# A change to a kernel

A Trainium2 kernel in Tile. Each change is traced through the code before it is run; then its result is given, and at the end why.

## The inputs

From the reference program:

~~~python
kernel_name = 'mk_flamingo_gated_d1_seqx_r4_4e5f4d'
~~~

The reference program's inputs, by name, type and shape:

~~~text
x: float32 [8, 256, 512]
ctx_2048: float32 [8, 256, 512]
mask_BxS2_bk0: bool [8, 256]
g_xattn: float32 [1]
g_ffn: float32 [1]
L0_ffn_w_router: float32 [8, 512]
L0_ffn_w_gate: float32 [8, 192, 512]
L0_ffn_w_up: float32 [8, 192, 512]
L0_ffn_w_down: float32 [8, 512, 192]
~~~

## The kernel

This version passes the check below.

~~~python
import math
from contextlib import ExitStack
import concourse.bass as bass
import concourse.tile as tile
from concourse import mybir
from concourse.masks import make_identity
from concourse._compat import with_exitstack
FP = mybir.dt.float32
I32 = mybir.dt.int32
U32 = mybir.dt.uint32
AF = mybir.ActivationFunctionType
ALU = mybir.AluOpType
AX = mybir.AxisListType
PSUM = bass.MemoryType.PSUM
DRAM = bass.MemoryType.DRAM
PE, DVE, ACT, POOL, SP = (getattr(mybir.EngineType, n) for n in ("PE", "DVE", "Activation", "Pool", "SP"))
P = 128
B, S, D, M = 8, 256, 512, 256
E, I = 8, 192
T = B * S
TT = S // P
NT = T // P
HC = D // P
MC = M // P
IH = I // 2
NQ = 2 * NT + E - 1
EPS = 1e-5
SC = 1.0 / math.sqrt(D)
BIG = 1e30
@with_exitstack
def gated_xattn_moe(ctx: ExitStack, tc: tile.TileContext, x, ctxn, ctxT, mask, g_x, g_f, wr, wgu, wd, out):
    nc = tc.nc
    const = ctx.enter_context(tc.tile_pool(name="const", bufs=1))
    wp = ctx.enter_context(tc.tile_pool(name="w", bufs=1))
    xp = ctx.enter_context(tc.tile_pool(name="x", bufs=NT))
    cp = ctx.enter_context(tc.tile_pool(name="ctx", bufs=3))
    wk = ctx.enter_context(tc.tile_pool(name="work", bufs=1))
    sm_ = ctx.enter_context(tc.tile_pool(name="small", bufs=4))
    rt = ctx.enter_context(tc.tile_pool(name="route", bufs=1))
    ps = ctx.enter_context(tc.tile_pool(name="ps", bufs=8, space=PSUM))
    dr = ctx.enter_context(tc.tile_pool(name="dr", bufs=1, space=DRAM))
    def row(shape, name):
        return wk.tile(shape, FP, tag="row", bufs=10, name=name)
    def half(shape, name):
        return wk.tile(shape, FP, tag="half", bufs=8, name=name)
    def bank(shape, name):
        return ps.tile(shape, FP, tag="ps", name=name)
    ident = const.tile([P, P], FP, name="ident")
    make_identity(nc, ident)
    ones = const.tile([P, P], FP, name="ones")
    nc.gpsimd.memset(ones, 1.0)
    below = const.tile([P, P], FP, name="below")
    nc.gpsimd.affine_select(out=below, in_=ones, pattern=[[1, P]], compare_op=ALU.is_gt, fill=0.0,
                            base=0, channel_multiplier=-1)
    col = const.tile([P, P], FP, name="col")
    nc.gpsimd.iota(col, pattern=[[1, P]], base=0, channel_multiplier=0, allow_small_or_imprecise_dtypes=True)
    tok = const.tile([P, NT], FP, name="tok")
    nc.gpsimd.iota(tok, pattern=[[P, NT]], base=0, channel_multiplier=1, allow_small_or_imprecise_dtypes=True)
    cnt = const.tile([P, NT], FP, name="cnt")
    nc.gpsimd.iota(cnt, pattern=[[P, NT]], base=0, channel_multiplier=0, allow_small_or_imprecise_dtypes=True)
    keep = const.tile([P, E, NT], FP, name="keep")
    nc.gpsimd.memset(keep, 1.0)
    nc.gpsimd.memset(keep[:, :, 0:1], 0.0)
    mhalf = const.tile([P, 1], FP, name="mhalf")
    nc.gpsimd.memset(mhalf, -0.5)
    xs, cs = [], []
    for b in range(B):
        for t in range(TT):
            xt = xp.tile([P, D], FP, tag="xt", name=f"x_{b}_{t}")
            xs.append(xt)
    def load_batch(b):
        for t in range(TT):
            r = b * S + t * P
            nc.sync.dma_start(out=xs[b * TT + t], in_=x[r:r + P, :])
        mk = cp.tile([P, M], mask.dtype, tag="mk", name=f"mk_{b}")
        nc.sync.dma_start(out=mk, in_=mask[b:b + 1, :].broadcast_to([P, M]))
        cT = cp.tile([P, HC, M], FP, tag="cT", name=f"cT_{b}")
        nc.sync.dma_start(out=cT, in_=ctxT[b])
        cn = cp.tile([P, MC, D], FP, tag="cn", name=f"cn_{b}")
        nc.sync.dma_start(out=cn, in_=ctxn[b].rearrange("(c p) d -> p c d", p=P))
        cs.append((mk, cT, cn))
    load_batch(0)
    gates = const.tile([P, 2], FP, name="gates")
    nc.sync.dma_start(out=gates[:, 0:1], in_=g_x.unsqueeze(0).broadcast_to([P, 1]))
    nc.sync.dma_start(out=gates[:, 1:2], in_=g_f.unsqueeze(0).broadcast_to([P, 1]))
    tg = const.tile([P, 2], FP, name="tg")
    nc.scalar.activation(tg, gates, AF.Tanh)
    hg = const.tile([P, 1], FP, name="hg")
    nc.vector.tensor_scalar(hg, tg[:, 1:2], 0.5, None, ALU.mult)
    wr_sb = wp.tile([P, HC, E], FP, name="wr_sb")
    nc.sync.dma_start(out=wr_sb, in_=wr)
    load_batch(1)
    load_batch(2)
    wgu_sb = wp.tile([P, HC, E * 2 * I], FP, name="wgu_sb")
    wd_sb = wp.tile([IH, 2, E * D], FP, name="wd_sb")
    def load_expert(e):
        nc.sync.dma_start(out=wgu_sb[:, :, e * 2 * I:(e + 1) * 2 * I], in_=wgu[:, :, e * 2 * I:(e + 1) * 2 * I])
        nc.sync.dma_start(out=wd_sb[:, :, e * D:(e + 1) * D], in_=wd[:, :, e * D:(e + 1) * D])
    xn_d = dr.tile([T, D], FP, name="xn_d")
    y_d = dr.tile([NQ * P, D], FP, name="y_d")
    lg = rt.tile([P, NT, E], FP, name="lg")
    mx = rt.tile([P, NT, 8], FP, name="mx")
    ix = rt.tile([P, NT, 8], U32, name="ix")
    KEEP = {}
    def stats(src, nm):
        st = sm_.tile([P, 6], FP, tag="st", name=f"st_{nm}")
        nc.vector.bn_stats(st, src)
        mv = sm_.tile([P, 2], FP, tag="mv", name=f"mv_{nm}")
        nc.vector.bn_aggr(mv, st)
        rs = sm_.tile([P, 1], FP, tag="rs", name=f"rs_{nm}")
        nc.vector.tensor_scalar(mv[:, 1:2], mv[:, 1:2], EPS, None, ALU.add)
        nc.gpsimd.tensor_tensor(rs, mv[:, 1:2], mhalf, ALU.pow)
        return mv, rs
    def turned(src, nm, n=P):
        pt = bank([P, HC, n], f"pt_{nm}")
        for c in range(HC):
            nc.tensor.transpose(pt[:, c, :], src[:, c * P:(c + 1) * P], ident)
        dst = wk.tile([P, HC, n], FP, tag="xT", bufs=4, name=f"xT_{nm}")
        nc.scalar.copy(dst, pt)
        return dst
    def batch_head(b):
        mk = cs[b][0]
        neg = half([P, M], f"neg_{b}")
        nc.vector.tensor_scalar(neg, mk, -1.0, BIG, ALU.add, ALU.mult)
        vg = sm_.tile([P, 1], FP, tag="vg", name=f"vg_{b}")
        nc.vector.tensor_reduce(vg, mk, AX.X, ALU.max)
        nc.vector.tensor_mul(vg, vg, tg[:, 0:1])
        KEEP["neg", b], KEEP["vg", b] = neg, vg
    def a_stats(i):
        KEEP["mva", i], KEEP["rsa", i] = stats(xs[i], f"a{i}")
    def a_norm(i):
        mv, rs = KEEP.pop(("mva", i)), KEEP.pop(("rsa", i))
        nb = sm_.tile([P, 1], FP, tag="nb", name=f"nb_{i}")
        nc.vector.scalar_tensor_tensor(nb, mv[:, 0:1], -1.0, rs, ALU.mult, ALU.mult)
        y = row([P, D], f"xa_{i}")
        nc.scalar.activation(y, xs[i], AF.Identity, bias=nb, scale=rs)
        KEEP["xa", i] = y
    def a_turn(i):
        KEEP["xaT", i] = turned(KEEP.pop(("xa", i)), f"a{i}")
    def a_scores(i):
        xT, cT = KEEP.pop(("xaT", i)), cs[i // TT][1]
        psc = bank([P, M], f"psc_{i}")
        for c in range(HC):
            nc.tensor.matmul(psc, lhsT=xT[:, c, :], rhs=cT[:, c, :], start=(c == 0), stop=(c == HC - 1))
        sc = half([P, M], f"sc_{i}")
        nmx = sm_.tile([P, 1], FP, tag="nmx", name=f"nmx_{i}")
        nc.vector.tensor_tensor_reduce(sc, psc, KEEP["neg", i // TT], -SC, BIG, ALU.add, ALU.min, nmx)
        pr = half([P, M], f"pr_{i}")
        den = sm_.tile([P, 1], FP, tag="den", name=f"den_{i}")
        nc.scalar.activation(pr, sc, AF.Exp, bias=nmx, scale=-1.0, accum_out=den)
        r = sm_.tile([P, 1], FP, tag="r", name=f"r_{i}")
        KEEP["pr", i], KEEP["r", i], KEEP["den", i] = pr, r, den
    def a_probs(i):
        pr = KEEP.pop(("pr", i))
        ppt = bank([P, MC, P], f"ppt_{i}")
        for c in range(MC):
            nc.tensor.transpose(ppt[:, c, :], pr[:, c * P:(c + 1) * P], ident)
        prT = half([P, MC, P], f"prT_{i}")
        nc.scalar.copy(prT, ppt)
        r, den = KEEP["r", i], KEEP.pop(("den", i))
        nc.vector.reciprocal(r, den)
        nc.vector.tensor_mul(r, r, KEEP["vg", i // TT])
        KEEP["prT", i] = prT
    def a_values(i):
        prT, cn = KEEP.pop(("prT", i)), cs[i // TT][2]
        pav = bank([P, D], f"pav_{i}")
        for c in range(MC):
            nc.tensor.matmul(pav, lhsT=prT[:, c, :], rhs=cn[:, c, :], start=(c == 0), stop=(c == MC - 1))
        nc.vector.scalar_tensor_tensor(xs[i], pav, KEEP.pop(("r", i)), xs[i], ALU.mult, ALU.add)
        KEEP["mvf", i], KEEP["rsf", i] = stats(xs[i], f"f{i}")
    def f_norm(i):
        mv, rs = KEEP.pop(("mvf", i)), KEEP.pop(("rsf", i))
        y = row([P, D], f"xf_{i}")
        nc.vector.tensor_scalar(y, xs[i], mv[:, 0:1], rs, ALU.subtract, ALU.mult)
        nc.gpsimd.dma_start(out=xn_d[i * P:(i + 1) * P, :], in_=y)
        KEEP["xf", i] = y
    def f_turn(i):
        KEEP["xfT", i] = turned(KEEP.pop(("xf", i)), f"f{i}")
    def f_logits(i):
        xT = KEEP.pop(("xfT", i))
        plg = bank([P, E], f"plg_{i}")
        for c in range(HC):
            nc.tensor.matmul(plg, lhsT=xT[:, c, :], rhs=wr_sb[:, c, :], start=(c == 0), stop=(c == HC - 1))
        nc.vector.tensor_copy(lg[:, i, :], plg)
        nc.vector.max(mx[:, i, :], lg[:, i, :])
        nc.vector.max_index(ix[:, i, :], mx[:, i, :], lg[:, i, :])
    def on(f, i):
        if 0 <= i < NT:
            f(i)
    with tc.manual_schedule(engines={PE, DVE, ACT, POOL, SP}):
        a_stats(0)
        batch_head(0)
        a_stats(1)
        a_norm(0)
        for s in range(NT + 5):
            on(a_stats, s + 2)
            on(a_turn, s)
            on(a_norm, s + 1)
            on(f_logits, s - 4)
            on(a_probs, s - 2)
            if s % TT == 0 and 0 < s < NT:
                batch_head(s // TT)
            on(a_scores, s - 1)
            on(a_values, s - 2)
            on(f_turn, s - 3)
            on(f_norm, s - 2)
            if s % TT == 1 and s // TT + 3 < B:
                load_batch(s // TT + 3)
            if 3 <= s < 3 + E:
                load_expert(s - 3)
    K2 = 2 * NT
    ixf = rt.tile([P, NT, 2], FP, name="ixf")
    nc.vector.tensor_copy(ixf, ix[:, :, 0:2])
    ex = rt.tile([P, NT], FP, name="ex")
    nc.vector.tensor_sub(ex, mx[:, :, 1], mx[:, :, 0])
    nc.scalar.activation(ex, ex, AF.Exp)
    w12 = rt.tile([P, 2, NT], FP, name="w12")
    one = rt.tile([P, NT], FP, name="one")
    nc.vector.tensor_scalar(one, ex, 1.0, None, ALU.add)
    nc.vector.reciprocal(one, one)
    nc.vector.tensor_scalar(w12[:, 0, :], one, hg, None, ALU.mult)
    nc.vector.tensor_mul(w12[:, 1, :], ex, w12[:, 0, :])
    m1 = rt.tile([P, E, NT], FP, name="m1")
    m2 = rt.tile([P, E, NT], FP, name="m2")
    both = rt.tile([P, E, NT], FP, name="both")
    ecol = col[:, 0:E].unsqueeze(2).broadcast_to([P, E, NT])
    for m, k in ((m1, 0), (m2, 1)):
        nc.vector.tensor_tensor(m, ecol, ixf[:, :, k].unsqueeze(1).broadcast_to([P, E, NT]), ALU.is_equal)
    nc.vector.tensor_add(both, m1, m2)
    ppx = bank([P, E, NT], "ppx")
    nc.tensor.matmul(ppx, lhsT=below, rhs=both, start=True, stop=True)
    ptt = bank([P, E, NT], "ptt")
    nc.tensor.matmul(ptt, lhsT=ones, rhs=both, start=True, stop=True)
    tot = rt.tile([P, E, NT], FP, name="tot")
    nc.vector.tensor_copy(tot, ptt)
    inc = rt.tile([P, E, NT], FP, name="inc")
    nc.vector.tensor_tensor_scan(inc.rearrange("p e t -> p (e t)"), keep.rearrange("p e t -> p (e t)"),
                                 tot.rearrange("p e t -> p (e t)"), 0.0, ALU.mult, ALU.add)
    rank = rt.tile([P, E, NT], FP, name="rank")
    nc.vector.tensor_sub(rank, inc, tot)
    nc.vector.tensor_add(rank, rank, ppx)
    more = rt.tile([P, E, NT], FP, name="more")
    nc.vector.tensor_tensor(more, inc[:, :, NT - 1:NT].broadcast_to([P, E, NT]),
                            cnt.unsqueeze(1).broadcast_to([P, E, NT]), ALU.is_gt)
    nti = rt.tile([P, E], FP, name="nti")
    nc.vector.tensor_reduce(nti, more, AX.X, ALU.add)
    end = rt.tile([P, E], FP, name="end")
    nc.vector.tensor_tensor_scan(end, ones[:, 0:E], nti, 0.0, ALU.mult, ALU.add)
    base = rt.tile([P, E], FP, name="base")
    nc.vector.tensor_sub(base, end, nti)
    nc.vector.scalar_tensor_tensor(rank, base.unsqueeze(2).broadcast_to([P, E, NT]), float(P), rank, ALU.mult, ALU.add)
    pos = rt.tile([P, 2, NT], FP, name="pos")
    for k, m in enumerate((m1, m2)):
        nc.vector.tensor_mul(m, m, rank)
        nc.vector.tensor_reduce(pos[:, k, :], m.rearrange("p e t -> p t e"), AX.X, ALU.add)
    posi = rt.tile([P, 2, NT], I32, name="posi")
    nc.vector.tensor_copy(posi, pos)
    qr_i = rt.tile([P, 2, K2], I32, name="qr_i")
    flat = posi.rearrange("p k t -> p (k t)")
    nc.vector.tensor_scalar(qr_i[:, 0, :], flat, 7, None, ALU.arith_shift_right)
    nc.vector.tensor_scalar(qr_i[:, 1, :], flat, P - 1, None, ALU.bitwise_and)
    qr = rt.tile([P, 2, K2], FP, name="qr")
    nc.vector.tensor_copy(qr, qr_i)
    later = rt.tile([1, NQ, E - 1], FP, name="later")
    nc.vector.tensor_tensor(later, col[0:1, 0:NQ].unsqueeze(2).broadcast_to([1, NQ, E - 1]),
                            end[0:1, 0:E - 1].unsqueeze(1).broadcast_to([1, NQ, E - 1]), ALU.is_ge)
    eq = rt.tile([1, NQ], FP, name="eq")
    nc.vector.tensor_reduce(eq, later, AX.X, ALU.add)
    eqi = rt.tile([1, NQ], I32, name="eqi")
    nc.vector.tensor_copy(eqi, eq)
    val = rt.tile([P, K2, 2, NQ], FP, name="val")
    at_q = rt.tile([P, K2, NQ], FP, name="at_q")
    nc.vector.tensor_tensor(at_q, col[:, 0:NQ].unsqueeze(1).broadcast_to([P, K2, NQ]),
                            qr[:, 0, :].unsqueeze(2).broadcast_to([P, K2, NQ]), ALU.is_equal)
    for k in range(2):
        nc.vector.tensor_tensor(val[:, k * NT:(k + 1) * NT, 0, :], at_q[:, k * NT:(k + 1) * NT, :],
                                tok.unsqueeze(2).broadcast_to([P, NT, NQ]), ALU.mult)
    nc.vector.tensor_tensor(val[:, :, 1, :], at_q,
                            w12.rearrange("p k t -> p (k t)").unsqueeze(2).broadcast_to([P, K2, NQ]), ALU.mult)
    plist = bank([P, 2 * NQ], "plist")
    CH = 8
    for c in range(K2 // CH):
        at_r = rt.tile([P, CH, P], FP, tag="at_r", bufs=2, name=f"at_r_{c}")
        nc.vector.tensor_tensor(at_r, col.unsqueeze(1).broadcast_to([P, CH, P]),
                                qr[:, 1, c * CH:(c + 1) * CH].unsqueeze(2).broadcast_to([P, CH, P]), ALU.is_equal)
        for j in range(CH):
            k = c * CH + j
            nc.tensor.matmul(plist, lhsT=at_r[:, j, :], rhs=val[:, k].rearrange("p a q -> p (a q)"),
                             start=(k == 0), stop=(k == K2 - 1))
    ids = rt.tile([P, NQ], U32, name="ids")
    nc.vector.tensor_copy(ids, plist[:, 0:NQ])
    wq = rt.tile([P, NQ], FP, name="wq")
    nc.vector.tensor_copy(wq, plist[:, NQ:2 * NQ])
    xgT, gu, hh = {}, {}, {}
    ex_q = {}
    def gather(q):
        xg = row([P, D], f"xg_{q}")
        nc.gpsimd.indirect_dma_start(out=xg, out_offset=None, in_=xn_d[:, :],
                                     in_offset=bass.IndirectOffsetOnAxis(ap=ids[:, q:q + 1], axis=0))
        return xg
    def turn(q):
        xgT[q] = turned(xg[q], f"g{q}")
    def gate_up(q):
        v = nc.values_load(eqi[0:1, q:q + 1], engines=[PE], min_val=0, max_val=E - 1,
                           skip_runtime_bounds_check_because="a sum of seven comparisons")
        ex_q[q] = v
        pgu = bank([P, 2 * I], f"pgu_{q}")
        for c in range(HC):
            nc.tensor.matmul(pgu, lhsT=xgT[q][:, c, :], rhs=wgu_sb[:, c, bass.ds(v * (2 * I), 2 * I)],
                             start=(c == 0), stop=(c == HC - 1))
        th = half([P, I], f"th_{q}")
        nc.scalar.activation(th, pgu[:, 0:I], AF.Tanh, scale=0.5)
        nc.vector.scalar_tensor_tensor(th, th, 1.0, pgu[:, 0:I], ALU.add, ALU.mult)
        h = half([P, I], f"h_{q}")
        nc.vector.tensor_mul(h, th, pgu[:, I:2 * I])
        hh[q] = h
    hTs = {}
    def flip(q):
        pht = bank([IH, 2, P], f"pht_{q}")
        for k in range(2):
            nc.tensor.transpose(pht[:, k, :], hh[q][:, k * IH:(k + 1) * IH], ident)
        hT = half([IH, 2, P], f"hT_{q}")
        nc.vector.tensor_copy(hT, pht)
        hTs[q] = hT
    def down(q):
        hT = hTs[q]
        py = bank([P, D], f"py_{q}")
        for k in range(2):
            nc.tensor.matmul(py, lhsT=hT[:, k, :], rhs=wd_sb[:, k, bass.ds(ex_q[q] * D, D)],
                             start=(k == 0), stop=(k == 1))
        y = row([P, D], f"y_{q}")
        nc.scalar.activation(y, py, AF.Copy, scale=wq[:, q:q + 1])
        nc.sync.dma_start(out=y_d[q * P:(q + 1) * P, :], in_=y)
    AHEAD = 4
    xg = [gather(q) for q in range(AHEAD)]
    with tc.manual_schedule(engines={PE, DVE, ACT, POOL}):
        turn(0)
        turn(1)
        for q in range(NQ + 2):
            if q + AHEAD < NQ:
                xg.append(gather(q + AHEAD))
            if q < NQ:
                gate_up(q)
            if 1 <= q <= NQ:
                flip(q - 1)
            if q + 2 < NQ:
                turn(q + 2)
            if q >= 2:
                down(q - 2)
    for g in range(NT):
        yy = []
        for k in range(2):
            yg = row([P, D], f"yg_{g}_{k}")
            nc.gpsimd.indirect_dma_start(out=yg, out_offset=None, in_=y_d[:, :],
                                         in_offset=bass.IndirectOffsetOnAxis(ap=posi[:, k, g:g + 1].bitcast(U32), axis=0))
            yy.append(yg)
        for yg in yy:
            nc.vector.tensor_add(xs[g], xs[g], yg)
        nc.sync.dma_start(out=out[g * P:(g + 1) * P, :], in_=xs[g])
def kernel(x, ctx_2048, mask_BxS2_bk0, g_xattn, g_ffn, L0_ffn_w_router, L0_ffn_w_gate, L0_ffn_w_up, L0_ffn_w_down):
    import numpy as np
    import concourse.bacc as bacc
    from concourse.bass_utils import run_bass_kernel_spmd
    x, ctxn, mask, g_x, g_f, wr, wg, wu, wd = (np.asarray(a) for a in (
        x, ctx_2048, mask_BxS2_bk0, g_xattn, g_ffn, L0_ffn_w_router, L0_ffn_w_gate, L0_ffn_w_up, L0_ffn_w_down))
    c = np.ascontiguousarray
    wgu = np.concatenate([wg, wu], axis=1)
    arrays = {
        "x": c(x.reshape(T, D)),
        "ctxn": c(ctxn),
        "ctxT": c(ctxn.reshape(B, M, HC, P).transpose(0, 3, 2, 1)),
        "mask": c(mask),
        "g_x": c(g_x),
        "g_f": c(g_f),
        "wr": c(wr.reshape(E, HC, P).transpose(2, 1, 0)),
        "wgu": c(wgu.reshape(E * 2 * I, HC, P).transpose(2, 1, 0)),
        "wd": c(wd.reshape(E, D, 2, IH).transpose(3, 2, 0, 1).reshape(IH, 2, E * D)),
    }
    nc = bacc.Bacc("TRN2", target_bir_lowering=False, num_devices=1)
    args = [nc.dram_tensor(k, a.shape, mybir.dt.from_np(a.dtype), kind="ExternalInput").ap() for k, a in arrays.items()]
    args.append(nc.dram_tensor("out", (T, D), FP, kind="ExternalOutput").ap())
    with tile.TileContext(nc) as tc:
        gated_xattn_moe(tc, *args)
    r = run_bass_kernel_spmd(nc, [arrays], core_ids=[0])
    return r.results[0]["out"].reshape(B, S, D)
~~~

## The check

Each version is built for the chip and then run in the instruction-level simulator with its race detector on. The run must end, and the outputs must be finite and agree with the reference within bounds. A version can fail by a data race, a semaphore race, a deadlock, NaN or inf, wrong values, a read of memory that it has not written, or a refusal by the build. The simulator fills memory that was never written with NaN and refuses most reads of bytes that still belong to an earlier tile. Tile gives a tile its slot at its first write; tiles of one tag take their slots in the order in which the code first writes them, while other ready work may be reordered; a deadlock over slots is found when the kernel is built. The race detector takes semaphore waits and drains, with what follows from them, as order. Queue order serves between TensorE's matmuls and transposes, except in the row-tile case below; on another engine it does not order a compute instruction's write after an earlier compute instruction's read, whatever the distance. It also counts as data races, when nothing orders them, two engines on one PSUM bank and 32-partition quadrant, reads included; two matmuls from different row tiles of one tiling mode into one bank and quadrant; and two Pool instructions in which different Q7 cores both read or both write the same 16 partitions, the cores being counted from each operand's start partition. A wait on an engine's compute instruction covers its earlier compute instructions. Most reads of SBUF or PSUM bytes last written under another tensor's name are refused, padding included.

## Change 1, to the kernel above

~~~diff
--- before.py
+++ after.py
@@ -23,7 +23,13 @@
 HC = D // P
 MC = M // P
 IH = I // 2
-NQ = 2 * NT + E - 1
+EJ = E + 1
+NL = 2 * EJ
+LT = T // P
+NQ = NT + E - 1
+Q2 = 32
+NS = Q2 + NQ
+N0 = NT + 3
 EPS = 1e-5
 SC = 1.0 / math.sqrt(D)
 BIG = 1e30
@@ -39,30 +45,56 @@
     rt = ctx.enter_context(tc.tile_pool(name="route", bufs=1))
     ps = ctx.enter_context(tc.tile_pool(name="ps", bufs=8, space=PSUM))
     dr = ctx.enter_context(tc.tile_pool(name="dr", bufs=1, space=DRAM))
+    apart = []
+    def make(pool, size, tag, bufs, shape, name):
+        if not apart:
+            return pool.tile(shape, FP, tag=tag, bufs=bufs, name=name)
+        key = "bank" if tag == "ps" else name.split("_")[0]
+        if key not in apart[0]:
+            apart[0][key] = pool.tile([P, size], FP, tag=tag, bufs=bufs, name=name)
+        n = math.prod(shape[1:])
+        v = apart[0][key][0:shape[0], 0:n]
+        return v if len(shape) == 2 else v.rearrange("p (a b) -> p a b", a=shape[1])
     def row(shape, name):
-        return wk.tile(shape, FP, tag="row", bufs=10, name=name)
+        return make(wk, 512, "row", 10, shape, name)
     def half(shape, name):
-        return wk.tile(shape, FP, tag="half", bufs=8, name=name)
+        return make(wk, 256, "half", 8, shape, name)
+    def chunks(shape, name):
+        return make(wk, 512, "xT", 4, shape, name)
     def bank(shape, name):
-        return ps.tile(shape, FP, tag="ps", name=name)
+        return make(ps, 512, "ps", 8, shape, name)
     ident = const.tile([P, P], FP, name="ident")
     make_identity(nc, ident)
     ones = const.tile([P, P], FP, name="ones")
     nc.gpsimd.memset(ones, 1.0)
+    mhalf = const.tile([P, 1], FP, name="mhalf")
+    nc.gpsimd.memset(mhalf, -0.5)
+    warm = const.tile([P, 1], FP, name="warm")
+    nc.scalar.activation(warm, mhalf, AF.Exp)
     below = const.tile([P, P], FP, name="below")
     nc.gpsimd.affine_select(out=below, in_=ones, pattern=[[1, P]], compare_op=ALU.is_gt, fill=0.0,
                             base=0, channel_multiplier=-1)
-    col = const.tile([P, P], FP, name="col")
-    nc.gpsimd.iota(col, pattern=[[1, P]], base=0, channel_multiplier=0, allow_small_or_imprecise_dtypes=True)
-    tok = const.tile([P, NT], FP, name="tok")
-    nc.gpsimd.iota(tok, pattern=[[P, NT]], base=0, channel_multiplier=1, allow_small_or_imprecise_dtypes=True)
-    cnt = const.tile([P, NT], FP, name="cnt")
-    nc.gpsimd.iota(cnt, pattern=[[P, NT]], base=0, channel_multiplier=0, allow_small_or_imprecise_dtypes=True)
-    keep = const.tile([P, E, NT], FP, name="keep")
+    rest = const.tile([P, P], FP, name="rest")
+    nc.gpsimd.affine_select(out=rest, in_=ones, pattern=[[-1, P]], compare_op=ALU.is_ge, fill=0.0,
+                            base=0, channel_multiplier=1)
+    ecol = const.tile([P, 2, EJ], FP, name="ecol")
+    nc.gpsimd.iota(ecol, pattern=[[0, 2], [1, EJ]], base=0, channel_multiplier=0, allow_small_or_imprecise_dtypes=True)
+    lbase = const.tile([1, NL], FP, name="lbase")
+    nc.gpsimd.iota(lbase, pattern=[[T, NL]], base=0, channel_multiplier=0, allow_small_or_imprecise_dtypes=True)
+    ltile = const.tile([P, NL], FP, name="ltile")
+    nc.gpsimd.iota(ltile, pattern=[[-LT, NL]], base=0, channel_multiplier=0, allow_small_or_imprecise_dtypes=True)
+    nc.gpsimd.tensor_scalar(ltile[:, E:EJ], ltile[:, E:EJ], float(Q2), None, ALU.add)
+    keep = const.tile([P, NL], FP, name="keep")
     nc.gpsimd.memset(keep, 1.0)
-    nc.gpsimd.memset(keep[:, :, 0:1], 0.0)
-    mhalf = const.tile([P, 1], FP, name="mhalf")
-    nc.gpsimd.memset(mhalf, -0.5)
+    nc.gpsimd.memset(keep[:, E:EJ], 0.0)
+    qv = const.tile([P, 1], FP, name="qv")
+    nc.gpsimd.iota(qv, pattern=[[0, 1]], base=0, channel_multiplier=1, allow_small_or_imprecise_dtypes=True)
+    iw = const.tile([P, NT, 2, 2], FP, name="iw")
+    nc.gpsimd.iota(iw[:, :, :, 0], pattern=[[P, NT], [0, 2]], base=0, channel_multiplier=1,
+                   allow_small_or_imprecise_dtypes=True)
+    none = const.tile([P, NL * LT, 2], FP, name="none")
+    nc.gpsimd.memset(none, 0.0)
+    nc.gpsimd.memset(none[:, :, 0:1], float(T))
     xs, cs = [], []
     for b in range(B):
         for t in range(TT):
@@ -84,9 +116,7 @@
     nc.sync.dma_start(out=gates[:, 0:1], in_=g_x.unsqueeze(0).broadcast_to([P, 1]))
     nc.sync.dma_start(out=gates[:, 1:2], in_=g_f.unsqueeze(0).broadcast_to([P, 1]))
     tg = const.tile([P, 2], FP, name="tg")
-    nc.scalar.activation(tg, gates, AF.Tanh)
     hg = const.tile([P, 1], FP, name="hg")
-    nc.vector.tensor_scalar(hg, tg[:, 1:2], 0.5, None, ALU.mult)
     wr_sb = wp.tile([P, HC, E], FP, name="wr_sb")
     nc.sync.dma_start(out=wr_sb, in_=wr)
     load_batch(1)
@@ -96,11 +126,17 @@
     def load_expert(e):
         nc.sync.dma_start(out=wgu_sb[:, :, e * 2 * I:(e + 1) * 2 * I], in_=wgu[:, :, e * 2 * I:(e + 1) * 2 * I])
         nc.sync.dma_start(out=wd_sb[:, :, e * D:(e + 1) * D], in_=wd[:, :, e * D:(e + 1) * D])
-    xn_d = dr.tile([T, D], FP, name="xn_d")
-    y_d = dr.tile([NQ * P, D], FP, name="y_d")
-    lg = rt.tile([P, NT, E], FP, name="lg")
+    xn_d = dr.tile([T + 1, D], FP, name="xn_d")
+    x2_d = dr.tile([T + 1, D], FP, name="x2_d")
+    acc_d = dr.tile([T + 1, D], FP, name="acc_d")
+    list_d = dr.tile([NL * T, 2], FP, name="list_d")
+    nc.gpsimd.dma_start(out=list_d.rearrange("(p r) c -> p r c", p=P), in_=none)
+    for d in (xn_d, x2_d, acc_d):
+        nc.gpsimd.dma_start(out=d[T:T + 1, :], in_=none[0:1].rearrange("p r c -> p (r c)")[:, 0:D])
     mx = rt.tile([P, NT, 8], FP, name="mx")
     ix = rt.tile([P, NT, 8], U32, name="ix")
+    rank = bank([P, NL], "rank")
+    nc.tensor.matmul(rank, lhsT=ones[0:1, :], rhs=lbase, start=True, stop=True)
     KEEP = {}
     def stats(src, nm):
         st = sm_.tile([P, 6], FP, tag="st", name=f"st_{nm}")
@@ -115,7 +151,7 @@
         pt = bank([P, HC, n], f"pt_{nm}")
         for c in range(HC):
             nc.tensor.transpose(pt[:, c, :], src[:, c * P:(c + 1) * P], ident)
-        dst = wk.tile([P, HC, n], FP, tag="xT", bufs=4, name=f"xT_{nm}")
+        dst = chunks([P, HC, n], f"xT_{nm}")
         nc.scalar.copy(dst, pt)
         return dst
     def batch_head(b):
@@ -124,7 +160,6 @@
         nc.vector.tensor_scalar(neg, mk, -1.0, BIG, ALU.add, ALU.mult)
         vg = sm_.tile([P, 1], FP, tag="vg", name=f"vg_{b}")
         nc.vector.tensor_reduce(vg, mk, AX.X, ALU.max)
-        nc.vector.tensor_mul(vg, vg, tg[:, 0:1])
         KEEP["neg", b], KEEP["vg", b] = neg, vg
     def a_stats(i):
         KEEP["mva", i], KEEP["rsa", i] = stats(xs[i], f"a{i}")
@@ -159,7 +194,7 @@
         nc.scalar.copy(prT, ppt)
         r, den = KEEP["r", i], KEEP.pop(("den", i))
         nc.vector.reciprocal(r, den)
-        nc.vector.tensor_mul(r, r, KEEP["vg", i // TT])
+        nc.vector.tensor_scalar(r, r, KEEP["vg", i // TT], tg[:, 0:1], ALU.mult, ALU.mult)
         KEEP["prT", i] = prT
     def a_values(i):
         prT, cn = KEEP.pop(("prT", i)), cs[i // TT][2]
@@ -172,7 +207,8 @@
         mv, rs = KEEP.pop(("mvf", i)), KEEP.pop(("rsf", i))
         y = row([P, D], f"xf_{i}")
         nc.vector.tensor_scalar(y, xs[i], mv[:, 0:1], rs, ALU.subtract, ALU.mult)
-        nc.gpsimd.dma_start(out=xn_d[i * P:(i + 1) * P, :], in_=y)
+        nc.sync.dma_start(out=x2_d[i * P:(i + 1) * P, :], in_=xs[i])
+        nc.sync.dma_start(out=xn_d[i * P:(i + 1) * P, :], in_=y)
         KEEP["xf", i] = y
     def f_turn(i):
         KEEP["xfT", i] = turned(KEEP.pop(("xf", i)), f"f{i}")
@@ -181,9 +217,48 @@
         plg = bank([P, E], f"plg_{i}")
         for c in range(HC):
             nc.tensor.matmul(plg, lhsT=xT[:, c, :], rhs=wr_sb[:, c, :], start=(c == 0), stop=(c == HC - 1))
-        nc.vector.tensor_copy(lg[:, i, :], plg)
-        nc.vector.max(mx[:, i, :], lg[:, i, :])
-        nc.vector.max_index(ix[:, i, :], mx[:, i, :], lg[:, i, :])
+        KEEP["plg", i] = plg
+    def f_choose(i):
+        plg = KEEP.pop(("plg", i))
+        nc.vector.max(mx[:, i, :], plg)
+        nc.vector.max_index(ix[:, i, :], mx[:, i, :], plg)
+        m = sm_.tile([P, 2, EJ], FP, tag="m", name=f"m_{i}")
+        nc.vector.tensor_tensor(m, ecol, ix[:, i, 0:2].unsqueeze(2).broadcast_to([P, 2, EJ]), ALU.is_equal)
+        KEEP["m", i] = m
+        if i % TT == TT - 1:
+            weights(i - TT + 1, i + 1)
+    def weights(lo, hi):
+        n = hi - lo
+        d = sm_.tile([P, n], FP, tag="d", name=f"d_{lo}")
+        nc.vector.tensor_sub(d, mx[:, lo:hi, 1], mx[:, lo:hi, 0])
+        nc.scalar.activation(d, d, AF.Exp)
+        o = sm_.tile([P, n], FP, tag="o", name=f"o_{lo}")
+        nc.vector.tensor_scalar(o, d, 1.0, None, ALU.add)
+        nc.vector.reciprocal(o, o)
+        nc.vector.tensor_scalar(iw[:, lo:hi, 0, 1], o, hg, None, ALU.mult)
+        nc.vector.tensor_mul(iw[:, lo:hi, 1, 1], d, iw[:, lo:hi, 0, 1])
+    def f_rank(i):
+        m = KEEP["m", i].rearrange("p k e -> p (k e)")
+        nc.tensor.matmul(rank, lhsT=below, rhs=m, start=False, stop=True, skip_group_check=True)
+        at = sm_.tile([P, 2, EJ], FP, tag="at", name=f"at_{i}")
+        nc.vector.tensor_mul(at, KEEP["m", i], rank.rearrange("p (k e) -> p k e", k=2))
+        pos = sm_.tile([P, 2], U32, tag="pos", name=f"pos_{i}")
+        with nc.allow_low_precision(reason="whole numbers under 2 ** 16"):
+            nc.vector.tensor_reduce(pos, at, AX.X, ALU.add)
+        nc.tensor.matmul(rank, lhsT=rest, rhs=KEEP.pop(("m", i)).rearrange("p k e -> p (k e)"), start=False, stop=True, skip_group_check=True)
+        KEEP["pos", i] = pos
+    def f_list(i):
+        pos = KEEP.pop(("pos", i))
+        for k in range(2):
+            free(nc.gpsimd.indirect_dma_start(
+                out=list_d[:, :], out_offset=bass.IndirectOffsetOnAxis(ap=pos[:, k:k + 1], axis=0),
+                in_=iw[:, i, k, :], in_offset=None), "list")
+    spacer = const.tile([1, 1], FP, name="spacer")
+    def free(inst, group):
+        nc.gpsimd.memset(spacer, 0.0)
+        inst = inst.ins
+        tc.declare_no_dep(inst, group=group, reason="other rows")
+        tc.add_to_no_dep_group(group, inst)
     def on(f, i):
         if 0 <= i < NT:
             f(i)
@@ -192,171 +267,158 @@
         batch_head(0)
         a_stats(1)
         a_norm(0)
-        for s in range(NT + 5):
+        for s in range(NT + 6):
             on(a_stats, s + 2)
             on(a_turn, s)
             on(a_norm, s + 1)
+            if s == 1:
+                nc.scalar.activation(tg, gates, AF.Tanh)
+                nc.vector.tensor_scalar(hg, tg[:, 1:2], 0.5, None, ALU.mult)
             on(f_logits, s - 4)
+            on(f_rank, s - 5)
             on(a_probs, s - 2)
             if s % TT == 0 and 0 < s < NT:
                 batch_head(s // TT)
             on(a_scores, s - 1)
+            on(f_choose, s - 4)
             on(a_values, s - 2)
             on(f_turn, s - 3)
             on(f_norm, s - 2)
+            on(f_list, s - 5)
             if s % TT == 1 and s // TT + 3 < B:
                 load_batch(s // TT + 3)
             if 3 <= s < 3 + E:
                 load_expert(s - 3)
-    K2 = 2 * NT
-    ixf = rt.tile([P, NT, 2], FP, name="ixf")
-    nc.vector.tensor_copy(ixf, ix[:, :, 0:2])
-    ex = rt.tile([P, NT], FP, name="ex")
-    nc.vector.tensor_sub(ex, mx[:, :, 1], mx[:, :, 0])
-    nc.scalar.activation(ex, ex, AF.Exp)
-    w12 = rt.tile([P, 2, NT], FP, name="w12")
-    one = rt.tile([P, NT], FP, name="one")
-    nc.vector.tensor_scalar(one, ex, 1.0, None, ALU.add)
-    nc.vector.reciprocal(one, one)
-    nc.vector.tensor_scalar(w12[:, 0, :], one, hg, None, ALU.mult)
-    nc.vector.tensor_mul(w12[:, 1, :], ex, w12[:, 0, :])
-    m1 = rt.tile([P, E, NT], FP, name="m1")
-    m2 = rt.tile([P, E, NT], FP, name="m2")
-    both = rt.tile([P, E, NT], FP, name="both")
-    ecol = col[:, 0:E].unsqueeze(2).broadcast_to([P, E, NT])
-    for m, k in ((m1, 0), (m2, 1)):
-        nc.vector.tensor_tensor(m, ecol, ixf[:, :, k].unsqueeze(1).broadcast_to([P, E, NT]), ALU.is_equal)
-    nc.vector.tensor_add(both, m1, m2)
-    ppx = bank([P, E, NT], "ppx")
-    nc.tensor.matmul(ppx, lhsT=below, rhs=both, start=True, stop=True)
-    ptt = bank([P, E, NT], "ptt")
-    nc.tensor.matmul(ptt, lhsT=ones, rhs=both, start=True, stop=True)
-    tot = rt.tile([P, E, NT], FP, name="tot")
-    nc.vector.tensor_copy(tot, ptt)
-    inc = rt.tile([P, E, NT], FP, name="inc")
-    nc.vector.tensor_tensor_scan(inc.rearrange("p e t -> p (e t)"), keep.rearrange("p e t -> p (e t)"),
-                                 tot.rearrange("p e t -> p (e t)"), 0.0, ALU.mult, ALU.add)
-    rank = rt.tile([P, E, NT], FP, name="rank")
-    nc.vector.tensor_sub(rank, inc, tot)
-    nc.vector.tensor_add(rank, rank, ppx)
-    more = rt.tile([P, E, NT], FP, name="more")
-    nc.vector.tensor_tensor(more, inc[:, :, NT - 1:NT].broadcast_to([P, E, NT]),
-                            cnt.unsqueeze(1).broadcast_to([P, E, NT]), ALU.is_gt)
-    nti = rt.tile([P, E], FP, name="nti")
-    nc.vector.tensor_reduce(nti, more, AX.X, ALU.add)
-    end = rt.tile([P, E], FP, name="end")
-    nc.vector.tensor_tensor_scan(end, ones[:, 0:E], nti, 0.0, ALU.mult, ALU.add)
-    base = rt.tile([P, E], FP, name="base")
-    nc.vector.tensor_sub(base, end, nti)
-    nc.vector.scalar_tensor_tensor(rank, base.unsqueeze(2).broadcast_to([P, E, NT]), float(P), rank, ALU.mult, ALU.add)
-    pos = rt.tile([P, 2, NT], FP, name="pos")
-    for k, m in enumerate((m1, m2)):
-        nc.vector.tensor_mul(m, m, rank)
-        nc.vector.tensor_reduce(pos[:, k, :], m.rearrange("p e t -> p t e"), AX.X, ALU.add)
-    posi = rt.tile([P, 2, NT], I32, name="posi")
-    nc.vector.tensor_copy(posi, pos)
-    qr_i = rt.tile([P, 2, K2], I32, name="qr_i")
-    flat = posi.rearrange("p k t -> p (k t)")
-    nc.vector.tensor_scalar(qr_i[:, 0, :], flat, 7, None, ALU.arith_shift_right)
-    nc.vector.tensor_scalar(qr_i[:, 1, :], flat, P - 1, None, ALU.bitwise_and)
-    qr = rt.tile([P, 2, K2], FP, name="qr")
-    nc.vector.tensor_copy(qr, qr_i)
-    later = rt.tile([1, NQ, E - 1], FP, name="later")
-    nc.vector.tensor_tensor(later, col[0:1, 0:NQ].unsqueeze(2).broadcast_to([1, NQ, E - 1]),
-                            end[0:1, 0:E - 1].unsqueeze(1).broadcast_to([1, NQ, E - 1]), ALU.is_ge)
-    eq = rt.tile([1, NQ], FP, name="eq")
-    nc.vector.tensor_reduce(eq, later, AX.X, ALU.add)
-    eqi = rt.tile([1, NQ], I32, name="eqi")
-    nc.vector.tensor_copy(eqi, eq)
-    val = rt.tile([P, K2, 2, NQ], FP, name="val")
-    at_q = rt.tile([P, K2, NQ], FP, name="at_q")
-    nc.vector.tensor_tensor(at_q, col[:, 0:NQ].unsqueeze(1).broadcast_to([P, K2, NQ]),
-                            qr[:, 0, :].unsqueeze(2).broadcast_to([P, K2, NQ]), ALU.is_equal)
-    for k in range(2):
-        nc.vector.tensor_tensor(val[:, k * NT:(k + 1) * NT, 0, :], at_q[:, k * NT:(k + 1) * NT, :],
-                                tok.unsqueeze(2).broadcast_to([P, NT, NQ]), ALU.mult)
-    nc.vector.tensor_tensor(val[:, :, 1, :], at_q,
-                            w12.rearrange("p k t -> p (k t)").unsqueeze(2).broadcast_to([P, K2, NQ]), ALU.mult)
-    plist = bank([P, 2 * NQ], "plist")
-    CH = 8
-    for c in range(K2 // CH):
-        at_r = rt.tile([P, CH, P], FP, tag="at_r", bufs=2, name=f"at_r_{c}")
-        nc.vector.tensor_tensor(at_r, col.unsqueeze(1).broadcast_to([P, CH, P]),
-                                qr[:, 1, c * CH:(c + 1) * CH].unsqueeze(2).broadcast_to([P, CH, P]), ALU.is_equal)
-        for j in range(CH):
-            k = c * CH + j
-            nc.tensor.matmul(plist, lhsT=at_r[:, j, :], rhs=val[:, k].rearrange("p a q -> p (a q)"),
-                             start=(k == 0), stop=(k == K2 - 1))
-    ids = rt.tile([P, NQ], U32, name="ids")
-    nc.vector.tensor_copy(ids, plist[:, 0:NQ])
-    wq = rt.tile([P, NQ], FP, name="wq")
-    nc.vector.tensor_copy(wq, plist[:, NQ:2 * NQ])
-    xgT, gu, hh = {}, {}, {}
-    ex_q = {}
-    def gather(q):
-        xg = row([P, D], f"xg_{q}")
-        nc.gpsimd.indirect_dma_start(out=xg, out_offset=None, in_=xn_d[:, :],
+        u = rt.tile([P, NL], I32, name="u")
+        nc.vector.tensor_scalar(u, rank, float(P - 1), None, ALU.add)
+        nc.vector.tensor_scalar(u, u, 7, None, ALU.arith_shift_right)
+        nti = rt.tile([P, NL], FP, name="nti")
+        nc.vector.tensor_tensor(nti, u, ltile, ALU.add)
+        end = rt.tile([P, NL], FP, name="end")
+        nc.vector.tensor_tensor_scan(end, keep, nti, 0.0, ALU.mult, ALU.add)
+        past = rt.tile([P, NL - 1], FP, name="past")
+        nc.vector.tensor_scalar(past, end[:, 0:NL - 1], qv, None, ALU.is_le)
+        j = rt.tile([P, 1], FP, name="j")
+        nc.vector.tensor_reduce(j, past, AX.X, ALU.add)
+        begin = rt.tile([P, 1], FP, name="begin")
+        nc.vector.tensor_tensor_reduce(past, past, end[:, 0:NL - 1], 1.0, 0.0, ALU.mult, ALU.max, begin)
+        at = rt.tile([P, 1], FP, name="at")
+        nc.vector.tensor_scalar(at, j, float(LT), qv, ALU.mult, ALU.add)
+        src = rt.tile([P, 1], U32, name="src")
+        nc.vector.tensor_sub(src, at, begin)
+        lists = rt.tile([NS, P, 2], FP, name="lists")
+        nc.gpsimd.indirect_dma_start(out=lists.rearrange("q r c -> q (r c)"), out_offset=None,
+                                     in_=list_d.rearrange("(q r) c -> q (r c)", r=P),
+                                     in_offset=bass.IndirectOffsetOnAxis(ap=src[0:NS, :], axis=0))
+        pj = bank([1, NS], "pj")
+        nc.tensor.transpose(pj, j[0:NS, :], ident[0:NS, 0:NS])
+        eqi = rt.tile([1, NS], I32, name="eqi")
+        nc.vector.tensor_scalar(eqi[:, 0:Q2], pj[:, 0:Q2], float(E - 1), None, ALU.min)
+        nc.vector.tensor_scalar(eqi[:, Q2:NS], pj[:, Q2:NS], float(EJ), float(E - 1), ALU.subtract, ALU.min)
+        nt_i = rt.tile([1, 2], I32, name="nt_i")
+        nc.vector.tensor_copy(nt_i[:, 0:1], end[0:1, E - 1:E])
+        nc.vector.tensor_scalar(nt_i[:, 1:2], end[0:1, NL - 1:NL], float(Q2), None, ALU.subtract)
+        pid = bank([P, 2, NS], "pid")
+        for c in range(2):
+            nc.tensor.transpose(pid[:, c, :], lists[:, :, c], ident[0:NS, 0:NS])
+        ids = rt.tile([P, NS], U32, name="ids")
+        nc.vector.tensor_copy(ids, pid[:, 0, :])
+        wq = rt.tile([P, NS], FP, name="wq")
+        nc.vector.tensor_copy(wq, pid[:, 1, :])
+    def gather(src, q, name):
+        g = row([P, D], f"{name}_{q}")
+        nc.gpsimd.indirect_dma_start(out=g, out_offset=None, in_=src[:, :],
                                      in_offset=bass.IndirectOffsetOnAxis(ap=ids[:, q:q + 1], axis=0))
-        return xg
+        KEEP[name, q] = g
+    def scatter(dst, q, z, group):
+        free(nc.gpsimd.indirect_dma_start(out=dst, out_offset=bass.IndirectOffsetOnAxis(ap=ids[:, q:q + 1], axis=0),
+                                          in_=z, in_offset=None, bounds_check=T - 1, oob_is_err=False), group)
     def turn(q):
-        xgT[q] = turned(xg[q], f"g{q}")
+        KEEP["xgT", q] = turned(KEEP.pop(("xg", q)), f"g{q}")
     def gate_up(q):
         v = nc.values_load(eqi[0:1, q:q + 1], engines=[PE], min_val=0, max_val=E - 1,
-                           skip_runtime_bounds_check_because="a sum of seven comparisons")
-        ex_q[q] = v
+                           skip_runtime_bounds_check_because="a count of comparisons, at most E - 1")
+        KEEP["v", q] = v
+        xgT = KEEP.pop(("xgT", q))
         pgu = bank([P, 2 * I], f"pgu_{q}")
         for c in range(HC):
-            nc.tensor.matmul(pgu, lhsT=xgT[q][:, c, :], rhs=wgu_sb[:, c, bass.ds(v * (2 * I), 2 * I)],
+            nc.tensor.matmul(pgu, lhsT=xgT[:, c, :], rhs=wgu_sb[:, c, bass.ds(v * (2 * I), 2 * I)],
                              start=(c == 0), stop=(c == HC - 1))
         th = half([P, I], f"th_{q}")
         nc.scalar.activation(th, pgu[:, 0:I], AF.Tanh, scale=0.5)
         nc.vector.scalar_tensor_tensor(th, th, 1.0, pgu[:, 0:I], ALU.add, ALU.mult)
         h = half([P, I], f"h_{q}")
         nc.vector.tensor_mul(h, th, pgu[:, I:2 * I])
-        hh[q] = h
-    hTs = {}
+        KEEP["h", q] = h
     def flip(q):
+        h = KEEP.pop(("h", q))
         pht = bank([IH, 2, P], f"pht_{q}")
         for k in range(2):
-            nc.tensor.transpose(pht[:, k, :], hh[q][:, k * IH:(k + 1) * IH], ident)
+            nc.tensor.transpose(pht[:, k, :], h[:, k * IH:(k + 1) * IH], ident)
         hT = half([IH, 2, P], f"hT_{q}")
         nc.vector.tensor_copy(hT, pht)
-        hTs[q] = hT
+        KEEP["hT", q] = hT
     def down(q):
-        hT = hTs[q]
+        hT, v = KEEP.pop(("hT", q)), KEEP.pop(("v", q))
         py = bank([P, D], f"py_{q}")
         for k in range(2):
-            nc.tensor.matmul(py, lhsT=hT[:, k, :], rhs=wd_sb[:, k, bass.ds(ex_q[q] * D, D)],
+            nc.tensor.matmul(py, lhsT=hT[:, k, :], rhs=wd_sb[:, k, bass.ds(v * D, D)],
                              start=(k == 0), stop=(k == 1))
-        y = row([P, D], f"y_{q}")
-        nc.scalar.activation(y, py, AF.Copy, scale=wq[:, q:q + 1])
-        nc.sync.dma_start(out=y_d[q * P:(q + 1) * P, :], in_=y)
-    AHEAD = 4
-    xg = [gather(q) for q in range(AHEAD)]
-    with tc.manual_schedule(engines={PE, DVE, ACT, POOL}):
-        turn(0)
-        turn(1)
-        for q in range(NQ + 2):
-            if q + AHEAD < NQ:
-                xg.append(gather(q + AHEAD))
-            if q < NQ:
-                gate_up(q)
-            if 1 <= q <= NQ:
-                flip(q - 1)
-            if q + 2 < NQ:
-                turn(q + 2)
-            if q >= 2:
-                down(q - 2)
-    for g in range(NT):
-        yy = []
-        for k in range(2):
-            yg = row([P, D], f"yg_{g}_{k}")
-            nc.gpsimd.indirect_dma_start(out=yg, out_offset=None, in_=y_d[:, :],
-                                         in_offset=bass.IndirectOffsetOnAxis(ap=posi[:, k, g:g + 1].bitcast(U32), axis=0))
-            yy.append(yg)
-        for yg in yy:
-            nc.vector.tensor_add(xs[g], xs[g], yg)
-        nc.sync.dma_start(out=out[g * P:(g + 1) * P, :], in_=xs[g])
+        if q < Q2:
+            x2 = KEEP.pop(("x2", q))
+            nc.vector.scalar_tensor_tensor(x2, py, wq[:, q:q + 1], x2, ALU.mult, ALU.add)
+            scatter(acc_d[:, :], q, x2, "acc")
+        else:
+            y = row([P, D], f"y_{q}")
+            nc.scalar.activation(y, py, AF.Copy, scale=wq[:, q:q + 1])
+            KEEP["y", q] = y
+    def add(q):
+        y, a = KEEP.pop(("y", q)), KEEP.pop(("acc", q))
+        nc.vector.tensor_add(y, y, a)
+        scatter(out, q, y, "out")
+    AHEAD, LAG = 4, 4
+    def run(qs, side=None, after=None):
+        n = len(qs)
+        def at(f, s, *more):
+            if 0 <= s < n:
+                f(*more[:1], qs[s], *more[1:]) if more else f(qs[s])
+        for s in range(min(AHEAD, n)):
+            at(gather, s, xn_d, "xg")
+        for s in range(min(2, n)):
+            at(turn, s)
+        for s in range(n + LAG):
+            at(gather, s + AHEAD, xn_d, "xg")
+            if s < n and qs[s] < Q2:
+                at(gather, s, x2_d, "x2")
+            at(gate_up, s)
+            at(flip, s - 1)
+            at(turn, s + 2)
+            at(down, s - 2)
+            if side and s >= 2 and s - 2 < n and qs[s - 2] == after:
+                side()
+            if 0 <= s - 3 < n and qs[s - 3] >= Q2:
+                at(gather, s - 3, acc_d, "acc")
+            if 0 <= s - LAG < n and qs[s - LAG] >= Q2:
+                at(add, s - LAG)
+    def more_tiles(k):
+        if N0 < NQ:
+            v = nc.values_load(nt_i[0:1, k:k + 1], engines=[PE, DVE, ACT, POOL, SP], min_val=0, max_val=NQ,
+                               skip_runtime_bounds_check_because="tiles that the lists fill")
+            with tc.If(v > N0):
+                apart.append({})
+                for q in range(k * Q2 + N0, k * Q2 + NQ):
+                    gather(xn_d, q, "xg")
+                    gather(acc_d if k else x2_d, q, "acc" if k else "x2")
+                    turn(q)
+                    gate_up(q)
+                    flip(q)
+                    down(q)
+                    if k:
+                        add(q)
+                apart.clear()
+    with tc.manual_schedule(engines={PE, DVE, ACT, POOL, SP}):
+        run([*range(N0), *range(Q2, Q2 + N0)], lambda: more_tiles(0), N0 - 1)
+        more_tiles(1)
 def kernel(x, ctx_2048, mask_BxS2_bk0, g_xattn, g_ffn, L0_ffn_w_router, L0_ffn_w_gate, L0_ffn_w_up, L0_ffn_w_down):
     import numpy as np
     import concourse.bacc as bacc
~~~

### Trace

1. Hunks in order.
- Constants: EJ=9, NL=18, LT=16, NQ=23, Q2=32, NS=55, N0=19.
- `make`: inside the If one tile per name key; new constants `warm`, `rest`, `ecol` [P,2,9], `lbase` [1,18], `ltile`, `qv`, `iw` [P,16,2,2], `none` [P,288,2]; `keep` is now [P,18].
- Tanh of `gates` moves to step s=1 of the loop.
- DRAM `xn_d`, `x2_d`, `acc_d` get row T; `list_d` [36864,2] is prefilled; PSUM `rank` [P,18], tag "ps", is seeded by matmul.
- `turned` uses `chunks`; `vg` loses its gate, `r` takes it.
- `f_norm` stores `x2_d` and `xn_d` from SP.
- `f_choose`, `weights`, `f_rank`, `f_list`, `free` (no-dep groups, `spacer`).
- Routing is rewritten: `u`, `nti`, `end`, `past`, `j`, `begin`, `src`, `lists`, `pj`, `pid`.
- Expert stage: gathers of `x2_d`/`acc_d`, scatters to `acc_d`/`out`, two `tc.If` tails.

2. Are `tg` and `hg` written first? They are written at s=1. `a_probs(0)` reads `tg` at s=2; `weights(0,2)` reads `hg` at s=5. Both scalars of `tensor_scalar(r, r, vg, tg[:, 0:1])` are fp32 [P,1]. Closed.

3. Does `rank` accumulate properly? The seed with `start=True` writes all 128 partitions, 18 columns, so those bits are set. Column j holds 2048·j. `below` adds the count of earlier tokens in the tile; `rest` (p−f ≥ 0) adds the remainder, so every partition ends with base plus running total. The Trainium skill, "PSUM — Partial Sum Buffer", states that a matmul without the first flag adds where the bit is set, that the last flag does nothing, and that a synchronised read in mid-group is allowed. It warns that another first-flag matmul in the bank clears the bits; `rank` is a live tile with its own bank until `u` reads it, leaving 7 banks to rotate. Each other bank lives within one step, `plg` included (written and chosen at the same s).

4. Are list positions unique and `iw` ready? `m[:,k,e]` is one-hot, column k·9+e, so `pos` = 2048·(9k+e) + rank, at most 34815, under 36864 rows. Tile 0: `f_choose(0)` at s=4; at s=5 `f_rank(0)`, then `f_choose(1)` with `weights(0,2)`, then `f_list(0)`. Tile 15: `weights(14,16)` at s=19, `f_list(15)` at s=20, inside `range(22)`. The weight column precedes each scatter. Rows of different scatters are disjoint, as the "list" group declares.

5. What does the prefill hold? `none` has column 0 = 2048 and column 1 = 0; 128×288 = 36864 rows are covered. Row T of the three buffers takes the first 512 of 576 values: finite, alternating 2048 and 0. A padding token then feeds gate values in the thousands; Tanh saturates, the products stay finite, and the weight 0 removes them. No NaN follows.

6. Tile counts. `u` = (2048j + cnt + 127) >> 7 = 16j + ceil(cnt/128); `ltile` subtracts 16j. Column 8 has cnt 0, so `nti[8]` = 128 − 128 + 32 = 32; `keep[8]` = 0 resets the scan to 32. With ends 2,4,…,16, then 32,34,…,48,48: q=0 gives j=0, src 0; q=3 gives j=1, begin 2, src 17; q=18 gives j=8, begin 16, src 130, an empty list; q=32 gives j=9, begin 32, src 144; q=54 gives j=17, begin 48, src 278 < 288. For q=31 the least end is 16, so src ≤ 143, still list 8. All indices are in range. `eqi` clamps to 7, and `nt_i[1]` = end[17] − 32.

7. Operands. `max` and `max_index` take one stream from PSUM, `plg`. `at` takes `rank` as the only PSUM input. `is_equal` mixes fp32 `ecol` with uint32 `ix`, converted on read. The transposes `pj` [1,55] and `pid` [P,2,55] are fp32 with `ident[0:55,0:55]`; 440 bytes fit a bank. The integer-output reduce carries `allow_low_precision`. Whether the builder accepts `tc.If` inside `manual_schedule`, or `bounds_check` with these arguments, is not decided by printed lines.

8. Slots of tag "row", 10. In the first half at step s=10, live tiles are `xg` 12..14 (12 freed by `turn`), `x2` 8..10 and one or two awaiting their scatter: about 8. In the second half at step s: `xg` three, `y` s−4..s−2 three, `acc` two: 8, plus a scatter in flight. Every release depends on earlier code. At the first If (after `down(18)`, s=20) outside `xg` of positions 23, 24 are live, plus two row keys inside; "xT" holds positions 21, 22 plus one of 4; "half" holds `h`, `hT` and three keys of 8. Positions 19 and 20 have no `py` yet, so one bank suffices. No cycle appears.

9. Is `acc_d` complete before it is read? Scatters for q=0..18 end at s=20, the If tail follows, and the first `acc` gather (position 19) is at s=22. Each token has exactly one first choice, so rows 0..2047 are written once; padding id 2048 is dropped by `bounds_check=T - 1`, and row T was prefilled. The gathers are outside the "acc" group and so wait on the scatters. `out` is covered likewise through second choices, with the tail when more than 19 tiles are filled.

10. Do undeclared conflicts remain in the no-dep groups? Two scatters in flight each name the whole tensor as destination but write disjoint rows. Skipped padding rows write nothing. The source tiles differ per call outside the If. Inside the If, `x2` is one tile rewritten by the next gather, which is not in the group and so waits for the scatter's read. In `add`, `y` is rewritten by ScalarE, also outside the group. The prefill of `list_d` is outside "list" and stays ordered ahead. Whether `declare_no_dep` drops only same-group edges is not printed.

11. Pool neighbours. Consecutive scatters read `pos` and `iw` from partition 0, same cores per partition. `memset(spacer)` writes one partition from core 0 each time, a write after a write on one tile that Tile tracks. The `lists` gather reads `src[0:55]` from partition 0. No case of different cores on the same 16 partitions arises.

12. Shared tiles in the If. The one bank serves `pt`, `pgu`, `pht`, `py` in turn, each opened with a first-flag matmul or transpose and read only where just written. `hT` reads 96 partitions × 256, written by the copy. The keys "h", "hT", "th" are distinct. SBUF: `val`, `at_q`, `at_r` go, about 23 KiB; `none` and `lists` add about 3.3 KiB.

13. Weighing. No step reaches a certain fault. The riskiest new accesses are the mid-group read of `rank`, whose sum rests on the single `start=True` seed in a held bank, and the unordered scatters, closed by the unique `pos` of step 4 and `bounds_check=T - 1`. Remaining doubt lies in the race check on the no-dep scatters and in the build of the If. The forecast is a pass.

Verdict before the run: it passes the check (chance of passing: 62 in 100).

### Result

The version passed the check. It also gave the right result on a Trainium2 chip.

## Why change 1 passed

A near version deadlocked:

~~~text
DeadlockException: Deadlock detected!
Tile xT_g19_2521 (needed by I-2499, BassTileConditionalBlock from kernel.py::393) is waiting for a slot of tag 'xT' of pool 'work' (bufs=4); only 2 of that tag's slots are held (by xT_g34_2447, xT_g35_2483), but this control-flow block can't start until as many are free as its body uses.
If the tiles on a line above must be live at the same time, raise bufs= for their tag or give some of them another tag.
  line 420, in kernel: with tile.TileContext(nc) as tc:
~~~

From that version to this one (the hunks that bear on the fault; 3 others are left out):

~~~diff
--- before.py
+++ after.py
@@ -46,10 +46,22 @@
     ps = ctx.enter_context(tc.tile_pool(name="ps", bufs=8, space=PSUM))
     dr = ctx.enter_context(tc.tile_pool(name="dr", bufs=1, space=DRAM))
+    apart = []
+    def make(pool, size, tag, bufs, shape, name):
+        if not apart:
+            return pool.tile(shape, FP, tag=tag, bufs=bufs, name=name)
+        key = "bank" if tag == "ps" else name.split("_")[0]
+        if key not in apart[0]:
+            apart[0][key] = pool.tile([P, size], FP, tag=tag, bufs=bufs, name=name)
+        n = math.prod(shape[1:])
+        v = apart[0][key][0:shape[0], 0:n]
+        return v if len(shape) == 2 else v.rearrange("p (a b) -> p a b", a=shape[1])
     def row(shape, name):
-        return wk.tile(shape, FP, tag="row", bufs=10, name=name)
+        return make(wk, 512, "row", 10, shape, name)
     def half(shape, name):
-        return wk.tile(shape, FP, tag="half", bufs=8, name=name)
+        return make(wk, 256, "half", 8, shape, name)
+    def chunks(shape, name):
+        return make(wk, 512, "xT", 4, shape, name)
     def bank(shape, name):
-        return ps.tile(shape, FP, tag="ps", name=name)
+        return make(ps, 512, "ps", 8, shape, name)
     ident = const.tile([P, P], FP, name="ident")
     make_identity(nc, ident)
@@ -140,5 +152,5 @@
         for c in range(HC):
             nc.tensor.transpose(pt[:, c, :], src[:, c * P:(c + 1) * P], ident)
-        dst = wk.tile([P, HC, n], FP, tag="xT", bufs=4, name=f"xT_{nm}")
+        dst = chunks([P, HC, n], f"xT_{nm}")
         nc.scalar.copy(dst, pt)
         return dst
@@ -392,5 +406,15 @@
                                skip_runtime_bounds_check_because="tiles that the lists fill")
             with tc.If(v > N0):
-                run(range(k * Q2 + N0, k * Q2 + NQ))
+                apart.append({})
+                for q in range(k * Q2 + N0, k * Q2 + NQ):
+                    gather(xn_d, q, "xg")
+                    gather(acc_d if k else x2_d, q, "acc" if k else "x2")
+                    turn(q)
+                    gate_up(q)
+                    flip(q)
+                    down(q)
+                    if k:
+                        add(q)
+                apart.clear()
     with tc.manual_schedule(engines={PE, DVE, ACT, POOL, SP}):
         run([*range(N0), *range(Q2, Q2 + N0)], lambda: more_tiles(0), N0 - 1)
~~~

The easiest place to break is the first `tc.If(v > N0)`, which `side()` opens in the middle of `run`, after `down` of q=18 at s=20. By then `turn(s + 2)` has written the "xT" tiles of positions 21 and 22, that is q=34 and 35. Their readers, `gate_up` at s=21 and s=22, stand after the block, so two of the four slots stay held across it.

The deciding rule comes from the message: here the block cannot start until as many "xT" slots are free as its body uses. The near version called `run(range(k * Q2 + N0, k * Q2 + NQ))` inside the block. By the code that makes four "xT" tiles, q=19 to 22, against two free slots: `xT_g19_2521` waits while `xT_g34_2447` and `xT_g35_2483` wait for code behind the block.

This version does `apart.append({})` in the block, and `make` returns one tile per key through `if key not in apart[0]`. With `dst = chunks(...)` in `turned`, the body needs one "xT" slot: 2 + 1 ≤ 4. Likewise "row" needs 2 beside `xg` of positions 23 and 24, "half" 3 beside `h` and `hT`, and "ps" 1. No run shows whether the test inputs enter the block.

The trace in hindsight. Step 8 decided it: "xT" held by positions 21 and 22 plus one inside, the two holders the message names. It did not state the rule that a block needs its slots free at entry, and step 13 named the build of the If only as a remaining doubt, beside the scatters.

Step 10 is false in "In `add`, `y` is rewritten by ScalarE": `add` writes `y` with `nc.vector.tensor_add`; the ScalarE write is in `down`. Its "The source tiles differ per call outside the If" does not hold for `f_list` either: those scatters all read the one tile `iw`, at different slices.

Steps 7 and 10 left builder behaviour open. The result settles that `tc.If` inside `manual_schedule` and `bounds_check` build, and that the executed no-dep scatters raised no race. Step 12, on shared tiles in the block, is confirmed only if the block was entered, which is not shown.

To carry over. When a `tc.If` is opened in the middle of a software-pipelined loop, take each tag with tiles that the body does not use and that are still held by readers that stand after the block: count these, add the tiles the body uses, and compare the sum with `bufs`.
